# Two equivariant message-passing layers on a graph, with normalized node rows

A Trainium2 kernel in Tile, and a series of changes to it. Each change is traced through the code, then its result is given.

`windowed` walks `NT` batches of up to four tiles of 128 edges. GpSimd gathers rows of `sh.table1` three batches ahead into rooms, TensorE writes edge factors into the four-bank PSUM tile `eb`, VectorE multiplies them into the rows in place, and TensorE sums the rows per node window through one-hot matrices. `count_links` builds counts of source and destination pairs on the side, and the second layer multiplies those counts by node rows held as `upper` and `lower`. Work on finished node blocks is entered by `at` into the lists `first`, `early`, `late` and `dve` with a step and a rank, and the main loop runs the lists at fixed points of each step. Tracked accesses to each tile give the waits between engines, and one manual dependency paces the gathers.

## The inputs

The reference program's inputs, by name, type and shape:

~~~text
x: float32 [1250, 512]
src: int32 [40000]
dst: int32 [40000]
edge_attr_3: float32 [40000, 3]
edge_weight: float32 [40000]
L0_gnn_W1: float32 [128, 128]
L0_gnn_b1: float32 [128]
L0_gnn_W2: float32 [20, 384]
L0_gnn_b2: float32 [384]
L0_gnn_W3: float32 [128, 384]
L0_gnn_b3: float32 [384]
L0_gnn_U: float32 [128, 128]
L0_gnn_V: float32 [128, 128]
L0_gnn_Wu1: float32 [256, 128]
L0_gnn_bu1: float32 [128]
L0_gnn_Wu2: float32 [128, 384]
L0_gnn_bu2: float32 [384]
~~~

## The kernel

This version passes the check below. Parts that the changes do not touch are left out, as marked.

~~~python
import itertools
import math
from contextlib import ExitStack
import numpy as np
import concourse.bass as bass
import concourse.tile as tile
from concourse import mybir
from concourse._compat import with_exitstack
F32 = mybir.dt.float32
F16 = mybir.dt.float16
BF16 = mybir.dt.bfloat16
F32R = mybir.dt.float32r
I32 = mybir.dt.int32
AF = mybir.ActivationFunctionType
ALU = mybir.AluOpType
AX = mybir.AxisListType
PSUM = bass.MemoryType.PSUM
P = 128
C = 128
V = 3 * C
R_CUT = 1.4415
N_RBF = 20
EPS = 1e-05
MAGIC = 12582912.0
TWO_PI = float(np.nextafter(np.float32(2.0 * math.pi), np.float32(0.0)))
NORM = 0.5 * math.sqrt(2.0 / R_CUT)
FEAT = 32
BIAS_ROWS = 65
CARRY = 4
CHUNK = 512
TPC = CHUNK // P
CPG = 4
SHARE = 16
MARGIN = 8
WIN = SHARE + 2 * MARGIN
GSPAN = CPG * SHARE
REACH = GSPAN - SHARE + WIN
KEPT = P - 2 * MARGIN
LOW = 256
PARTS = 5
PACK = 4096.0
REC = 8
GROUP = 4
LEAD = 3
LAG = 2
def by_component(ap):
    return ap.rearrange("p (k c) -> p k c", k=3)
# ... lines 48 to 71 left out
):
# ... lines 73 to 75 left out
    NB = -(-n_nodes // P)
    tail = n_nodes - (NB - 1) * P
    NCH = -(-n_edges // CHUNK)
    NGR = -(-NCH // CPG)
    NCP = NGR * CPG
# ... lines 81 to 86 left out
    const = ctx.enter_context(tc.tile_pool(name="const", bufs=1))
    fields = ctx.enter_context(tc.tile_pool(name="fields", bufs=1))
    sh.counts = fields.tile([P, NB, NGR * GSPAN + REACH - GSPAN], F16, name="counts")
# ... lines 90 to 94 left out
    front = front_scope.enter_context(tc.tile_pool(name="front", bufs=1))
    ps_front = front_scope.enter_context(tc.tile_pool(name="ps_front", bufs=1, space=PSUM))
# ... lines 97 to 108 left out
    def numbers(shape, pattern, base, step, name):
        t = const.tile(shape, F32, name=name)
        nc.gpsimd.iota(
            t, pattern=pattern, base=base, channel_multiplier=step,
            allow_small_or_imprecise_dtypes=True,
        )
        return t
    def load(engine, ap, shape, name):
        t = const.tile(shape, F32, name=name)
        engine.dma_start(t, ap)
        return t
    warm = const.tile([P, 1], F32, name="warm")
    nc.vector.memset(warm, 0.0)
    bias_f = front.tile([BIAS_ROWS - 1 + 32, V + 2 * C], F32, name="bias_f")
    nc.vector.memset(bias_f, 0.0)
    sh.nodes = const.tile([P, NB * width], F32, name="nodes")
# ... lines 125 to 130 left out
    dst_r = front.tile([NCP, CHUNK], I32, name="dst_r")
    nc.gpsimd.memset(dst_r[unfilled:, :], inside)
    diff = front.tile([P, P], I32)
# ... lines 134 to 137 left out
    sh.more = const.tile([P, 3 * size], F32, name="more")
# ... lines 139 to 142 left out
    def load_all_nodes(engine, cols):
        for b0 in range(1, NB - 1, 4):
            load_nodes(engine, sh, sh.xt, b0, min(b0 + 4, NB - 1), cols)
        for b in (0, NB - 1):
            load_nodes(engine, sh, sh.xt, b, b + 1, cols)
# ... lines 148 to 163 left out
    ident = const.tile([P, P], F32)
    nc.vector.tensor_scalar(ident, diff, 0.0, None, op0=ALU.is_equal)
    ones = const.tile([P, P], F32)
    nc.vector.memset(ones, 1.0)
    sh.ones_r = const.tile([BIAS_ROWS, P], BF16, name="ones_r")
    nc.vector.tensor_copy(sh.ones_r, ones[:BIAS_ROWS, :])
    share = front.tile([NCP, 1], F32)
# ... lines 171 to 173 left out
    w2_sb = const.tile([P, V + CARRY], F32)
# ... lines 175 to 187 left out
    sh.number = const.tile([P, 2 * P], F16, name="number")
# ... lines 189 to 192 left out
    sh.basis = const.tile([P, TPC * CPG, FEAT], F32, name="basis")
    nc.gpsimd.memset(sh.basis[:, :, N_RBF:], 0.0)
    nc.gpsimd.memset(sh.basis[:, :, N_RBF], 1.0)
    sh.node_x = const.tile([P, width], F32, name="node_x")
    nc.gpsimd.memset(sh.node_x, 0.0)
    sh.ones, sh.ident, sh.lane, sh.part, sh.half_n = ones, ident, lane, part, half_n
    sh.carried = fields.tile([P, NGR, TPC * CPG, CARRY], F32, name="carried")
    sh.attr, sh.local = sh.carried[:, :, :, :3], sh.carried[:, :, :, 3]
    sh.weight = fields.tile([P, NGR, TPC * CPG], F32, name="weight")
    sh.src_i = fields.tile([P, NGR, TPC * CPG], I32, name="src_i")
    sh.src_f = fields.tile([P, NGR, TPC * CPG], F32, name="src_f")
    sh.table1 = tc.dram_tile([NB * P, V + 2 * C], F32, name="table1")
    sh.table2 = tc.dram_tile([NB * P, width], F32, name="table2")
    def by_tile(ps, t, col, per, to, bufs=2):
        tp = ps.tile([P, TPC, P], F32, name="tp", bufs=bufs)
# ... lines 208 to 215 left out
    sh.h_t = const.tile([C, NB * P], F32, name="h_t")
    by_block = sh.h_t.rearrange("c (b p) -> c b p", p=P)
    def turn_s(blocks):
        tp = ps_front.tile([P, 4 * P], F32, name="xs", bufs=2)
# ... lines 220 to 222 left out
        s_t = front.tile([C, 4 * P], F32, name="s_t", bufs=3)
        nc.scalar.copy(s_t[:, :n], tp[:, :n])
        return s_t[:, :n]
    def inner_layer(s_t, blocks):
        step = blocks[1] - blocks[0]
        hp = ps_front.tile([C, 4 * P], F32, name="pp", bufs=4)[:, : len(blocks) * P]
# ... lines 229 to 233 left out
    sh.bias = const.tile([BIAS_ROWS, V + 2 * C], BF16, name="bias")
# ... lines 235 to 249 left out
    def make_rows(blocks):
        for b in blocks:
            pp = ps_front.tile([P, 4 * P], F32, name="pp", bufs=4)[:, :V]
            nc.tensor.matmul(pp, sh.ones_r, sh.bias[:, :V], start=True, stop=False)
            nc.tensor.matmul(pp, by_block[:, b, :], sh.w3_sb, start=False, stop=True)
            table_row(nc, sh, pp, b, places_of_rows[b])
# ... lines 256 to 261 left out
    row_i = front.tile([P, 1], I32)
    nc.vector.tensor_copy(row_i, part)
    nc.vector.tensor_scalar(row_i, row_i, -WIN, None, op0=ALU.bitwise_and)
    place = front.tile([P, 3], F32)
    nc.vector.tensor_copy(place[:, 2:3], row_i)
    own = front.tile([P, 1], F32, name="own")
# ... lines 268 to 279 left out
    sh.sel = const.tile([P, 2, P], F32, name="sel")
# ... lines 281 to 284 left out
    local_r = front.tile([NCP, CHUNK], F32)
    nc.vector.tensor_scalar(local_r, dst_r, share, None, op0=ALU.subtract)
    ends = front.tile([NCP, 2], F32)
# ... lines 288 to 291 left out
    misses = front.tile([NCP, 1], F32)
# ... lines 293 to 296 left out
    missed_i = fields.tile([1, 1], I32)
    missed = ps_front.tile([1, 1], F32)
# ... lines 299 to 325 left out
def places(sh, b):
    low = MARGIN if b == 0 else 0
    return low, min(P, sh.n_nodes + MARGIN - b * P), b * P - MARGIN + low
def by_sixteen(n):
    whole = n // 16 * 16
    return [(first, end) for first, end in ((0, whole), (whole, n)) if end > first]
# ... lines 332 to 342 left out
def turns(nc, rbf, r, half_n, n):
    ratio = rbf.tile([P, n], F32, name="ratio")
    nc.vector.tensor_scalar(ratio, r, 1.0 / R_CUT, 1.0, op0=ALU.mult, op1=ALU.min)
    turn = rbf.tile([P, n, N_RBF + 1], F32, name="turn")
# ... lines 347 to 352 left out
    whole = rbf.tile([P, n, N_RBF + 1], F32, name="whole")
# ... lines 354 to 356 left out
def waves(nc, rbf, turn, n):
    wave = rbf.tile([P, n, N_RBF + 1], F32, name="wave")
    nc.scalar.activation(wave, turn, AF.Sin, scale=TWO_PI)
    return wave
def damp(nc, rbf, r, wave, basis, n):
    inv = rbf.tile([P, n], F32, name="inv")
    nc.vector.reciprocal(inv, r)
    nc.vector.scalar_tensor_tensor(inv, r, R_CUT, inv, op0=ALU.is_lt, op1=ALU.mult)
    cut = rbf.tile([P, n], F32, name="cut")
# ... lines 366 to 372 left out
def second_table(tc, sh):
    nc = tc.nc
    NB, width, x1, ident = sh.NB, sh.width, sh.x1, sh.ident
    with tc.tile_pool(name="upd1", bufs=1) as one, tc.tile_pool(
        name="upd2", bufs=1
    ) as two, tc.tile_pool(name="ps_upd", bufs=1, space=PSUM) as ps_upd:
        vu = one.tile([P, NB, V], F32)
        vv = one.tile([P, NB, V], F32)
# ... lines 381 to 384 left out
        for b in range(NB):
            tp = ps_upd.tile([P, 4, P], F32, name="tp", bufs=2)
            for i in range(4):
                nc.tensor.transpose(tp[:, i, :], x1[:, b, i * C : (i + 1) * C], ident)
            x_t = two.tile([P, 3, P], F32)
            nc.vector.tensor_copy(x_t, tp[:, :3, :])
            nc.scalar.copy(s_t[:, b, :], tp[:, 3, :])
            vu_p = ps_upd.tile([P, 3, C], F32)
            vut_p = ps_upd.tile([C, 3, P], F32)
# ... lines 394 to 400 left out
            vu_t = two.tile([C, 3, P], F32)
            nc.vector.tensor_copy(vu_t, vut_p)
            vv_p = ps_upd.tile([P, 3, C], F32)
# ... lines 404 to 407 left out
            square = two.tile([P, V], F32)
# ... lines 409 to 413 left out
        for b in range(NB):
            np_ = ps_upd.tile([P, P], F32, name="tp", bufs=2)
            nc.tensor.transpose(np_, length[:, b, :], ident)
            n_t = two.tile([C, P], F32)
            nc.vector.tensor_copy(n_t, np_)
            hp = ps_upd.tile([C, P], F32)
            nc.tensor.matmul(hp, sh.wu1_sb[:, 0, :], n_t, start=True, stop=False)
            nc.tensor.matmul(hp, sh.wu1_sb[:, 1, :], s_t[:, b, :], start=False, stop=True)
            h_t = two.tile([C, P], F32)
            nc.scalar.activation(h_t, hp, AF.Silu, bias=sh.bu1_sb)
            sp = ps_upd.tile([P, 2, C], F32)
# ... lines 425 to 428 left out
            s13 = two.tile([P, 2, C], F32)
            nc.vector.tensor_add(s13, sp, sh.bu2_sb)
            row = two.tile([P, width], F32)
# ... lines 432 to 436 left out
            prod = two.tile([P, V], F32)
            nc.vector.tensor_mul(prod, row[:, :V], vv[:, b, :])
            dot = two.tile([P, C], F32)
# ... lines 440 to 444 left out
def normalize(tc, sh, pool, row, y, low, high, node):
    nc = tc.nc
    stats = pool.tile([P, 6], F32, name="stats")
    nc.vector.bn_stats(stats, row)
    moments = pool.tile([P, 2], F32, name="moments")
    nc.vector.bn_aggr(moments, stats)
    scale = pool.tile([P, 1], F32, name="scale")
# ... lines 452 to 459 left out
def first_table(tc, sh):
    nc = tc.nc
    NB = sh.NB
    with tc.tile_pool(name="node1", bufs=1) as one, tc.tile_pool(
        name="node2", bufs=2
    ) as two, tc.tile_pool(name="ps_node", bufs=2, space=PSUM) as ps_node:
        s_t = one.tile([C, NB * P], F32)
        h_t = one.tile([C, NB * P], F32)
        for b0 in range(0, NB, 4):
            n = min(4, NB - b0)
            cols = slice(b0 * P, (b0 + n) * P)
            tp = ps_node.tile([P, 4 * P], F32)
# ... lines 472 to 474 left out
            hp = ps_node.tile([C, 4 * P], F32)
            nc.tensor.matmul(hp[:, : n * P], sh.w1_sb, s_t[:, cols], start=True, stop=True)
            nc.scalar.activation(h_t[:, cols], hp[:, : n * P], AF.Silu, bias=sh.b1_sb)
        for b in range(NB):
            pp = ps_node.tile([P, V], F32)
            nc.tensor.matmul(pp, sh.ones_r, sh.bias[:, :V], start=True, stop=False)
            nc.tensor.matmul(pp, h_t[:, b * P : (b + 1) * P], sh.w3_sb, start=False, stop=True)
            table_row(nc, sh, pp, b, two.tile([P, V + 2 * C], F32, name="row"))
# ... lines 483 to 490 left out
def windowed(tc, sh):
# ... lines 492 to 495 left out
    NP = NB * P
    BANK = 512
    EPG = TPC * CPG
    CASTS = 2
    assert NP == PARTS * LOW and P == 2 * GSPAN and WIN == 2 * SHARE and NGR == 2 * NB
    assert NB * width == 2 * CPG * (V + 2 * C)
    assert LOW == 2 * P and PARTS * REACH <= BANK and sh.n_nodes + MARGIN <= NP
    def lanes(g, i, j):
        c = g * CPG + j
        if c >= NCH:
            return 0
        n = CHUNK if c < NCH - 1 else last_rows
        return max(0, min(P, n - i * P))
    batches = [(g, i) for g in range(NGR) for i in range(TPC) if lanes(g, i, 0)]
    NT = len(batches)
    def tiles(g, i):
        return [j for j in range(CPG) if lanes(g, i, j)]
    def runs(g, i):
        out = []
        for j in tiles(g, i):
            if out and lanes(g, i, out[-1][-1]) == lanes(g, i, j):
                out[-1].append(j)
            else:
                out.append([j])
        return [(slice(js[0], js[-1] + 1), len(js), lanes(g, i, js[0])) for js in out]
    def group_rows(g):
        return max(j + 1 for j in range(CPG) if lanes(g, 0, j)) * WIN
    def last_tile(g, j):
        return max(i for i in range(TPC) if lanes(g, i, j))
    resid = tc.dram_tile([NP, width], F32, name="resid")
    spilled = tc.dram_tile([(NB + 2) * P, width], F32, name="spilled")
    counts = sh.counts
    by_group = counts.rearrange("s (p h) n -> s h p n", h=2)
    with tc.tile_pool(name="msg", bufs=4) as pool, tc.tile_pool(
        name="rbf", bufs=1
    ) as rbf, tc.manual_schedule(), ExitStack() as banks:
        number = sh.number
        turn = pool.tile([P, 2, N_RBF, EPG], F32, name="turn", bufs=1)
        upper, lower = (
            pool.tile([P, NB, width], F32R, name=name, bufs=1) for name in ("upper", "lower")
        )
        NE = NGR * EPG
        every = sh.weight.rearrange("p g t -> p (g t)")
        inv = pool.tile([P, V], F32, name="vv", bufs=1)[:, :NE]
        ratio = pool.tile([P, NE], F32, name="ratio", bufs=1)
        quarter = pool.tile([P, 1], F32, name="quarter", bufs=1)
        eps = pool.tile([P, 1], F32, name="eps", bufs=1)
        rooted = pool.tile([P, 1], F32, name="rooted", bufs=1)
        fade = pool.tile([P, NE], F32, name="fade", bufs=1)
        src_f = sh.src_f.rearrange("p g t -> p (g t)")
        low = pool.tile([P, NE], F32, name="low", bufs=1)
        worth, less = every, src_f
        magic = pool.tile([P, 2], F32, name="magic", bufs=1)
        column = pool.tile([P, NE, 2], F16, name="column", bufs=1)
        part = pool.tile([P, V], F32, name="square", bufs=1)[:, :NE]
        def ratios():
            nc.vector.tensor_scalar(ratio, every, 1.0 / R_CUT, 1.0, op0=ALU.mult, op1=ALU.min)
            nc.vector.memset(quarter, 0.25 * TWO_PI)
            nc.vector.memset(eps, EPS)
        def cosines():
            nc.scalar.activation(fade, ratio, AF.Sin, bias=quarter, scale=-0.5 * TWO_PI)
        def fades(part):
            if part == 0:
                nc.vector.reciprocal(inv, every)
                return
            nc.vector.scalar_tensor_tensor(inv, every, R_CUT, inv, op0=ALU.is_lt, op1=ALU.mult)
            nc.vector.tensor_scalar(fade, fade, NORM, NORM, op0=ALU.mult, op1=ALU.add)
            nc.vector.tensor_mul(fade, fade, inv)
        def floors(to, size):
            nc.vector.tensor_scalar(
                to, src_f, 1.0 / size, -0.5 + 0.5 / size, op0=ALU.mult, op1=ALU.add
            )
            nc.vector.tensor_scalar(to, to, MAGIC, MAGIC, op0=ALU.add, op1=ALU.subtract)
# ... lines 569 to 588 left out
        sums = {1: pool.tile([P, width], F32, name="sums_1", bufs=2)}
        def work():
            return ps_work.tile([P, BANK], F32, name="work")
# ... lines 592 to 595 left out
        def gather(t, behind=None):
            g, i = batches[t]
            rows_t = next(rooms)
            for j in tiles(g, i):
                n = lanes(g, i, j)
                got = nc.gpsimd.indirect_dma_start(
                    out=rows_t[:n, j, :],
                    out_offset=None,
                    in_=sh.table1,
                    in_offset=bass.IndirectOffsetOnAxis(
                        ap=sh.src_i[:n, g, i * CPG + j : i * CPG + j + 1], axis=0
                    ),
                )
                if behind is not None and j == 0:
                    tc.add_manual_dep(
                        got.ins, behind.ins.name, sync,
                        reason="so that rows come while PE is ahead of DVE",
                    )
            clear_rest(t, rows_t, nc.gpsimd)
            rows_of[t] = rows_t
        def make_turns(g, n, part):
            shape = [P, n, N_RBF, EPG]
            args = turn[:, :n].rearrange("p g n t -> p (g n t)")
            if part == 0:
                share = ratio[:, g * EPG : (g + n) * EPG].rearrange("p (g t) -> p g t", t=EPG)
                nc.vector.tensor_mul(
                    turn[:, :n], share[:, :, None, :].to_broadcast(shape),
                    sh.half_n[:, None, :, None].to_broadcast(shape),
                )
            elif part == 1:
                wholes[g] = rbf.tile([P, 2 * N_RBF * EPG], F32, name="whole")[:, : n * N_RBF * EPG]
# ... lines 627 to 635 left out
        def make_basis(g):
            nc.vector.tensor_mul(
                basis[:, :, :N_RBF],
                turn[:, (g + 1) % 2 if g else 0].rearrange("p n t -> p t n"),
                fade[:, g * EPG : (g + 1) * EPG, None].to_broadcast([P, EPG, N_RBF]),
            )
        def carry(g):
            nc.scalar.copy(basis[:, :, N_RBF + 1 : N_RBF + 1 + CARRY], sh.carried[:, g])
        def turn_basis(g):
            tp = work()
# ... lines 646 to 650 left out
            turned[g] = pool.tile([P, TPC, P], F32, name="basis_t", bufs=2)
            nc.scalar.copy(turned[g].rearrange("p i e -> p (i e)"), tp)
        def clear_rest(t, tile, engine=nc.vector):
            g, i = batches[t]
            for j in tiles(g, i):
                m = lanes(g, i, j)
                if m < P:
                    engine.memset(tile[m:, j], 0.0)
        def make_hot(t):
            hots[t] = pool.tile([P, CPG, WIN], F32, name="hot", bufs=2)
            spread[t] = pool.tile([P, CPG, 3, WIN], F32, name="spread", bufs=2)
            clear_rest(t, hots[t])
            clear_rest(t, spread[t])
            for js, n, m in runs(*batches[t]):
                shape = [m, n, WIN]
                nc.vector.tensor_tensor(
                    hots[t][:m, js, :],
                    lane[:m, None, :WIN].to_broadcast(shape),
                    eb[:m, js, V + 3 : V + 4].to_broadcast(shape),
                    op=ALU.is_equal,
                )
        def make_spread(t):
            for js, n, m in runs(*batches[t]):
                shape = [m, n, 3, WIN]
                nc.vector.tensor_mul(
                    spread[t][:m, js],
                    hots[t][:m, js, None, :].to_broadcast(shape),
                    eb[:m, js, V : V + 3, None].to_broadcast(shape),
                )
        def distances(t):
            g, i = batches[t]
            onehots[t] = pool.tile([P, CPG, P], F16, name="one", bufs=3)
            for j in tiles(g, i):
                e = g * EPG + i * CPG + j
                nc.scalar.activation(
                    onehots[t][:, j, :], number[:, :P], AF.Abs, bias=low[:, e : e + 1]
                )
        def mark_sources(t):
            g, i = batches[t]
            for j in tiles(g, i):
                e = g * EPG + i * CPG + j
                one = onehots[t][:, j, :]
                nc.scalar.activation(
                    one, one, AF.Relu, scale=less[:, e : e + 1], bias=worth[:, e : e + 1]
                )
        def edge_factors(t):
            g, i = batches[t]
            for j in tiles(g, i):
                rows = slice(j * FEAT, j * FEAT + N_RBF + 1 + CARRY)
                made = nc.tensor.matmul(
                    eb[:, j, : V + CARRY], turned[g][rows, i, :], sh.w2_sb[rows, :],
                    start=True, stop=True,
                )
            return made
        def messages(t):
            g, i = batches[t]
            msg = rows_of.pop(t)
            make_hot(t)
            for js, n, m in runs(g, i):
                nc.vector.tensor_mul(msg[:m, js, V:], msg[:m, js, V:], eb[:m, js, C:V])
            make_spread(t)
            for js, n, m in runs(g, i):
                nc.vector.tensor_mul(
                    msg[:m, js, :V].rearrange("p t (k c) -> p t k c", k=3),
                    msg[:m, js, :V].rearrange("p t (k c) -> p t k c", k=3),
                    eb[:m, js, None, :C].to_broadcast([m, n, 3, C]),
                )
            make_pair(t)
            msgs[t] = msg
        def make_pair(t):
            g, i = batches[t]
            pair = pool.tile([P, CPG, PARTS * WIN], F16, name="pair", bufs=2)
            for js, n, m in runs(g, i):
                e = g * EPG + i * CPG + js.start
                shape = [m, n, PARTS * WIN // 2, 2]
                nc.vector.tensor_tensor(
                    pair[:m, js, :].rearrange("p t (l h) -> p t l h", h=2),
                    number[:m, : PARTS * WIN].rearrange("p (l h) -> p l h", h=2)[
                        :, None
                    ].to_broadcast(shape),
                    column[:m, e : e + n, None, :].to_broadcast(shape),
                    op=ALU.is_equal,
                )
            pairs[t] = pair
        def add_messages(t):
            g, i = batches[t]
            if i == 0:
                aggs[g] = ps_sum.tile([P, width], F32, name="agg")
            agg, msg, js = aggs[g], msgs.pop(t), tiles(g, i)
            for j in js:
                nc.tensor.matmul(
                    agg[j * WIN : (j + 1) * WIN, :], hots[t][:, j, :],
                    msg[:, j, :width], start=(i == 0), stop=False, skip_group_check=True,
                )
            for c in range(3):
                for j in js:
                    nc.tensor.matmul(
                        agg[j * WIN : (j + 1) * WIN, c * C : (c + 1) * C],
                        spread[t][:, j, c, :], msg[:, j, width:],
                        start=False, stop=(i == last_tile(g, j) and c == 2),
                        skip_group_check=True,
                    )
        def count_links(t):
            g, i = batches[t]
            if i == 0:
                adjs[g] = ps_sum.tile([P, BANK], F32, name="adj")
            adj, one, pair, js = adjs[g], onehots.pop(t), pairs.pop(t), tiles(g, i)
            to = adj[:, : PARTS * REACH].rearrange("s (p n) -> s p n", n=REACH)
            for j in js:
                m = lanes(g, i, j)
                at = j * SHARE
                nc.tensor.matmul(
                    to[:, :, at : at + WIN], one[:m, j, :],
                    pair[:m, j, :].rearrange("e (p n) -> e p n", n=WIN),
                    start=(i == 0 and j == js[0]), stop=(i == last_tile(g, j)),
                    skip_group_check=True,
                )
        def close_group(g):
            agg, rows = aggs.pop(g), group_rows(g)
            if g % 2 == 0:
                assert rows == P
                sums[g] = pool.tile([P, width], F32, name="sums_0", bufs=1)
                nc.scalar.copy(sums[g], agg)
            else:
                if rows < KEPT:
                    assert rows == P - WIN
                    nc.vector.memset(sums[g][rows:KEPT, :], 0.0)
# ... lines 778 to 780 left out
            high = pool.tile([P, PARTS, REACH], F32, name="high", bufs=1)[:, :, : reach(g)]
            nc.scalar.activation(high, adj, AF.Identity, scale=1.0 / PACK, bias=magic[:, 0:1])
            both = pool.tile([P, 2, PARTS, REACH], F16, name="both", bufs=1)[:, :, :, : reach(g)]
            nc.scalar.activation(both[:, 1], high, AF.Identity, bias=magic[:, 1:2])
            boths[g] = both
            if g % 2 and g + 2 < NGR:
                assert rows == P
                sums[g + 2] = pool.tile([P, width], F32, name="sums_1", bufs=2)
                nc.scalar.copy(sums[g + 2][P - WIN :, :], agg[P - WIN :, :])
        def low_counts(g):
            both = boths[g]
            nc.vector.scalar_tensor_tensor(
                both[:, 0], both[:, 1], -PACK, links(g), op0=ALU.mult, op1=ALU.add
            )
            del adjs[g]
# ... lines 796 to 805 left out
        def reach(g):
            return tiles(g, 0)[-1] * SHARE + WIN
        def links(g):
            return adjs[g][:, : PARTS * REACH].rearrange("s (p n) -> s p n", n=REACH)[:, :, : reach(g)]
        x1s = {}
        blks = {}
        def sum_block(b, k):
            if k == 0:
                blks[b] = (
                    work() if b < NB - 1 else ps_sum.tile([P, BANK], F32, name="begun")
# ... lines 816 to 820 left out
        def fetch_nodes(b):
            if b == NB - 1:
                rows = sh.n_nodes + MARGIN - b * P
                nc.gpsimd.memset(node_x[rows // 32 * 32 :, :], 0.0)
            load_nodes(nc.sync, sh, node_x[:, None, :], b, b + 1, slice(0, width), b)
        def take_block(b):
            blk, xb = blks.pop(b), node_x
            x1 = pool.tile([P, width], F32, name="x1", bufs=2)
# ... lines 829 to 835 left out
        def keep_rest(b):
            both = sh.h_t[:, :width]
            nc.vector.tensor_add(both, x1s[b], node_x)
            if b == NB - 1:
                rest[b] = both
                return
            nc.sync.dma_start(resid[b * P : (b + 1) * P, :], both)
        upd = {}
        by_vector = NB - 2, NB - 1
        def turn_nodes(b):
            tp = work() if b < NB - 1 else ps_sum.tile([P, width], F32, name="agg")
# ... lines 847 to 850 left out
            x_t = pool.tile([P, 4, P], F32, name="x_t", bufs=1)
            nc.scalar.copy(x_t.rearrange("p i n -> p (i n)"), tp)
            upd[b] = [x_t]
        def times_u(b):
            x_t = upd[b][0]
            vu_p = work() if b < NB - 1 else ps_sum.tile([P, BANK], F32, name="adj")
# ... lines 857 to 863 left out
        def keep_vu(b):
            vu = pool.tile([P, V], F32, name="vu", bufs=1)
            nc.scalar.copy(vu, upd[b][1])
            upd[b][1] = vu
        def times_uv(b):
            x_t = upd[b][0]
            vv_p = work() if b < NB - 1 else ps_sum.tile([P, BANK], F32, name="begun")
# ... lines 871 to 874 left out
            square = pool.tile([P, V], F32, name="square", bufs=1)
            nc.scalar.activation(square, vv_p[:, :V], AF.Square)
            vv = vv_p[:, :V]
            if b < NB - 1:
                vv = pool.tile([P, V], F32, name="vv", bufs=1)
                nc.scalar.copy(vv, vv_p[:, :V])
            upd[b].extend((vv, square))
        def over_parts(out, flat, first):
            parts = flat.rearrange("p (c k) -> p k c", k=3)
            for k in range(3):
                lhs, rhs = (parts[:, k, :], ident) if first else (ident, parts[:, k, :])
                nc.tensor.matmul(out, lhs, rhs, start=(first and k == 0), stop=(k == 2))
        def add_parts(b):
            flat = upd[b].pop()
            total = pool.tile([P, C], F32, name="s1", bufs=1)
            nc.vector.tensor_reduce(
                total, flat.rearrange("p (c k) -> p c k", k=3), AX.X, ALU.add
            )
            upd[b].append(total)
# ... lines 894 to 901 left out
        def ready_root():
            nc.scalar.activation(rooted, quarter, AF.Sqrt)
        def root(b):
            tp = upd[b].pop()
            n_t = pool.tile([C, P], F32, name="n_t", bufs=1)
            nc.scalar.activation(n_t, tp[:, :P], AF.Sqrt)
            upd[b].append(n_t)
        def hidden(b):
            x_t, vu, vv, n_t = upd[b]
            hp = work()
            nc.tensor.matmul(hp[:, :P], sh.wu1_sb[:, 0, :], n_t, start=True, stop=False)
            nc.tensor.matmul(hp[:, :P], sh.wu1_sb[:, 1, :], x_t[:, 3, :], start=False, stop=True)
            upd[b] = [hp, vu, vv]
        def curve(b):
            hp = upd[b][0]
            h_t = pool.tile([C, P], F32, name="h_t", bufs=1)
            nc.scalar.activation(h_t, hp[:, :P], AF.Silu, bias=sh.bu1_sb)
            if b == NB - 1:
                keep_vu(b)
            upd[b] = upd[b][1:] + [h_t]
        def layer(out, h_t, h, stop):
            bias = sh.bias[:, V + h * C : V + (h + 1) * C]
            nc.tensor.matmul(out, sh.ones_r, bias, start=True, stop=False)
            nc.tensor.matmul(out, h_t, sh.wu2_sb[:, h, :], start=False, stop=stop)
        def factors(b):
# ... lines 927 to 937 left out
            s1 = pool.tile([P, C], F32, name="s1", bufs=1)
# ... lines 939 to 948 left out
        def dot_row(b):
            vu, vv, h_t, s1 = upd[b]
            prod = pool.tile([P, V], F32, name="square", bufs=1)
            nc.vector.tensor_mul(prod, x1s[b][:, :V], vv)
            upd[b] = [h_t, prod]
# ... lines 954 to 980 left out
        ACCS = 1 + 2 + CPG
        def accumulator(b):
            if b == ACCS + 1:
                return work()
            if b in (0, ACCS):
                return ps_sum.tile([P, width], F32, name="agg")
            if b in (1, ACCS + 2):
                return ps_sum.tile([P, BANK], F32, name="adj")
            if b == 2:
                return ps_sum.tile([P, BANK], F32, name="begun")
            return eb[:, b - 3, :]
        def five_rows():
            to = next(rooms)
            return to.rearrange("p h f -> p (h f)").rearrange("p (n f) -> p n f", f=width)
        def rows_from(ap, first, n):
            return ap[first * P : (first + n) * P, :].rearrange("(n p) f -> p n f", p=P)
        def load_begun(first):
            n = min(5, len(chains) - first)
            to = five_rows()
            nc.sync.dma_start(to[:, :n, :], rows_from(spilled, first, n))
            for k in range(n):
                partial.setdefault(row_order[first + k][0], []).append(to[:, k, :])
# ... lines 1003 to 1009 left out
        def add_begun(bs):
            for b in bs:
                for part in partial.pop(b):
                    behind_rows(nc.gpsimd.tensor_add(rest[b], rest[b], part))
        def behind_rows(made):
            if ended:
                tc.add_manual_dep(
                    made.ins, ended[0].ins.name, sync,
                    reason="so that DVE ends the last rows with no other engine at its ports",
                )
        casts = {}
        def cast_counts(copy, name, bufs, size, blocks):
            to = pool.tile([P, size, P], F32R, name=name, bufs=bufs)
# ... lines 1023 to 1043 left out
        def begin_out(chain, a):
            b, begin, end = chain
            if a == begin:
                accs[b] = ps_sum.tile([P, BANK], F32, name="begun")
            products(accs[b], b, a, a + 1, a == begin, a == end - 1)
            if a == end - 1:
                to = pool.tile([P, width], F32, name="begun", bufs=1)
# ... lines 1051 to 1053 left out
        def add_out(b, first, end):
            new = b not in accs
            if new:
                accs[b] = accumulator(b)
            products(accs[b], b, first, end, new, end == NB)
        ending = {}
        def end_out(b):
            row = rest.pop(b)
            nc.vector.tensor_add(row, row, accs.pop(b))
            stats = pool.tile([P, 6], F32, name="stats")
            nc.vector.bn_stats(stats, row)
            moments = pool.tile([P, 2], F32, name="moments")
            nc.vector.bn_aggr(moments, stats)
            scale = pool.tile([P, 2], F32, name="scale")
# ... lines 1068 to 1083 left out
        def store_out(b, queue):
            row = ending.pop(b)
            low, high, node = places(sh, b)
            for i, j in by_sixteen(high - low):
                queue.dma_start(sh.out[node + i : node + j, :], row[low + i : low + j, :])
# ... lines 1089 to 1092 left out
        def at(when, step, rank, fn, *args):
            when.setdefault(step, []).append((rank, fn, args))
# ... lines 1095 to 1103 left out
        for g in range(1, NGR, 2):
            base, n = 4 * g - 4, min(2, NGR - g)
            at(dve, max(0, base - 3), 4, make_turns, g, n, 0)
            at(dve, max(0, base - 2), 5, make_turns, g, n, 1)
            at(dve, base - 1 if base else 1, 6, make_turns, g, n, 2)
            at(dve, base + 1, 7, make_turns, g, n, 3)
            at(dve, base + 2, 5, make_basis, g)
            at(early, base + 2, 7, carry, g)
            at(first, base + 3, 1, turn_basis, g)
            if n > 1:
                at(dve, base + 3, 4, make_basis, g + 1)
                at(early, base + 3, 7, carry, g + 1)
                at(early, base + 5, 1, turn_basis, g + 1)
        begins, ends = [], {}
        for b in range(NB):
            begin = last_step[2 * b + 1] + 1
            begins.append(begin)
            if b < NB - 1:
# ... lines 1122 to 1124 left out
                links_at = (
                    (dve, 1, 1, take_block), (dve, 4, 3, keep_rest), (early, 3, 6, turn_nodes),
                    (early, 4, 1, times_u), (late, 4, 1, times_uv), (late, 5, 1, lengths),
                    (first, 6, 3, root), (late, 6, 1, hidden), (first, 7, 1, curve),
                    (late, 7, 1, factors), (dve, 8, 1, scale_row),
                    (dve, 9 if begin + 10 < NT else 8, 3, dot_row),
                )
                last = (early, 10, 6)
            else:
                at(late, begin - 2, 9, sum_block, b, 0)
                at(late, begin, 1, sum_block, b, 1)
                links_at = (
                    (dve, 0, 3, take_block), (dve, 1, 2, keep_rest), (early, 1, 6, turn_nodes),
                    (early, 2, 1, times_uv), (late, 2, 1, times_u), (late, 3, 1, lengths),
                    (first, 4, 3, root), (early, 4, 1, hidden), (first, 5, 1, curve),
                    (early, 5, 1, factors), (dve, 6, 1, scale_row),
                    (dve, 6, 1, dot_row),
                )
                last = (first, 7, 1)
            if b in by_vector:
                for step in (4, 8) if b < NB - 1 else (2, 6):
                    if b < NB - 1 and step == 4:
                        at(first, begin + step + 1, 0, add_parts, b)
                    else:
                        at(dve, begin + step, 4, add_parts, b)
            at(dve, begin - 3, 9, fetch_nodes, b)
            for when, step, rank, fn in links_at:
                at(when, begin + step, rank, fn, b)
            when, step, rank = last
            if begin + step < NT:
                ends[b] = end = begin + step
                at(when, end, rank, end_row, b)
                parts = (first, end + 1, 2), (dve, end + 3, 2)
            else:
                ends[b] = end = begin + min(step, 9)
                at(first, end, 1, end_row, b)
                parts = ((dve, end, 9),) * 2 if b < NB - 1 else ((dve, end - 1, 2),)
            if b == NB - 3:
                parts = parts[0], (dve, NT - 1, 9)
            if b == NB - 2:
                parts = parts[0], (dve, begins[b] + 10, 5)
            for k, (when, step, rank) in enumerate(parts):
                at(when, step, rank, part_row, b, k)
        chains = (
# ... lines 1169 to 1172 left out
        for b, _, end in row_order:
            begun[b] = end
        units = [(chain, a) for chain in chains for a in range(*chain[1:])]
        slots = (
            (0, early), (1, late), (2, late), (3, late), (4, early),
            (4, late), (5, late), (6, late), (7, early), (7, late),
        )
        after = 0
        free_slots = [(8 * c + step, when) for c in range(4, NB) for step, when in slots]
        for chain, a in units:
            ready = max(ends[a] + 4, last_step[2 * chain[0] + 1] + 4, after)
            while free_slots[0][0] < ready:
                free_slots.pop(0)
            step, when = free_slots.pop(0)
            if a == chain[1]:
                block = (a, chain[2], chain[0], 1)
                at(dve, step - 1, 9, cast_counts, nc.scalar.copy, "cast", CASTS, NB - 1, [block])
            at(when, step, 8, begin_out, chain, a)
            after = step + 1 if a == chain[2] - 1 else step
        at(early, NT, 1, ready_root)
        at(dve, NT - 4, 2, load_rest, 0)
        for step, first_row in zip((NT - 2, NT - 1, NT + 1), range(0, len(chains), 5), strict=True):
            at(dve, step, 8, load_begun, first_row)
        at(dve, NT, 8, load_rest, 5)
        for step, bs in ((NT, (0, 1)), (NT + 1, (3, 2))):
            at(dve, step, 10, add_begun, bs)
        at(first, ends[NB - 1], 8, add_begun, (4, 5, 6))
        at(first, ends[NB - 1], 10, add_begun, (7,))
        old = NB - 1
        soonest = (4, 5, 6, 3, 0)
# ... lines 1203 to 1209 left out
        for when, step, n in spare:
            for b, a in itertools.islice(left, n):
                at(when, NT + step, 7, add_out, b, a, a + 1)
        assert next(left, None) is None
        copy = nc.gpsimd.tensor_copy
        at(
            dve, NT + 2, 8, cast_counts, copy, "cast_last", 1, NB + 2,
            [(old, NB, 0, NB), (begun[ACCS], old, ACCS, 1)],
        )
        for when, step, rank, bs in (
            (dve, NT - 2, 9, (4, 5)), (dve, NT - 2, 9, (6, 3, 0)), (first, ends[NB - 1], 0, (1, 2)),
            (first, ends[NB - 1], 9, (old,)), (first, ends[NB - 1], 11, (ACCS + 1,)),
        ):
            blocks = [(begun.get(b, 0), old, b, 1) for b in bs]
            by = nc.scalar.copy if bs == (1, 2) else copy
            at(when, step, rank, cast_counts, by, "cast", CASTS, NB - 1, blocks)
        def run(when, step):
            for _, fn, args in sorted(when.get(step, []), key=lambda task: task[0]):
                fn(*args)
        att_r, wgt_r = sh.att_r, sh.wgt_r
        def turn_u():
            tp = work()
            nc.tensor.transpose(tp[:, :C], sh.u_sb, ident)
            ut = pool.tile([C, P], F32, name="n_t", bufs=1)
            nc.scalar.copy(ut, tp[:, :C])
            upd["ut"] = ut
        def make_uv():
            tp = work()
            nc.tensor.matmul(tp[:, :C], upd.pop("ut"), sh.v_sb, start=True, stop=True)
            nc.scalar.copy(uv_sb, tp[:, :C])
        at(late, 1, 1, turn_u)
        at(late, 2, 1, make_uv)
        def turn_weights():
            sh.by_tile(ps_rows, wgt_r, 0, 1, sh.weight)
        def turn_attr(k):
            sh.by_tile(ps_rows, att_r, k, 3, sh.attr[:, :, :, k])
        uv_sb = pool.tile([C, C], F32, name="uv", bufs=1)
        with tc.tile_pool(name="ps_rows", bufs=1, space=PSUM) as ps_rows:
# ... lines 1248 to 1261 left out
        ps_work = banks.enter_context(tc.tile_pool(name="ps_work", bufs=1, space=PSUM))
        ps_sum = banks.enter_context(tc.tile_pool(name="ps_sum", bufs=1, space=PSUM))
        eb = ps_work.tile([P, CPG, BANK], F32, name="eb")
        turn_basis(0)
        distances(0)
        mark_sources(0)
        ahead = 3
        for t in range(min(ahead, NT)):
            gather(t)
        edge_factors(0)
        for t in range(max(*first, *early, *late, *dve) + 1):
            if t < NT:
                messages(t)
# ... lines 1275 to 1279 left out
            if t + 1 < NT:
                made = edge_factors(t + 1)
            if t + ahead < NT:
                gather(t + ahead, made if t + ahead < NT - 2 else None)
            run(late, t)
            run(dve, t)
        assert NB == ACCS + 3
        soon_out = 0, 3, 4
        for k, rows in enumerate((upper, lower)):
            for b in soon_out:
                nc.tensor.matmul(
                    accs[b], casts[old, b], rows[:, old, :], start=False, stop=(k == 1)
                )
        order = (0, 3, 4, 1, 2, 5, 6, ACCS, old, ACCS + 1)
# ... lines 1294 to 1307 left out
def general(tc, sh):
    with ExitStack() as ctx:
        _general(ctx, tc, sh)
def _general(ctx, tc, sh):
# ... lines 1312 to 1320 left out
    EP = max(p for p in range(1, P + 1) if n_edges % p == 0)
    EJ = n_edges // EP
    NG = n_edges // (GROUP * P) + NB
    NT = NG * GROUP
    edges = ctx.enter_context(tc.tile_pool(name="edges", bufs=1))
    sh.bu2_sb = edges.tile([P, 2, C], F32, name="bu2_sb")
# ... lines 1327 to 1337 left out
    sort_pool = sort_scope.enter_context(tc.tile_pool(name="sort", bufs=1))
    dst_i = sort_pool.tile([EP, EJ], I32)
    nc.sync.dma_start(dst_i, sh.dst.rearrange("(p j) -> p j", p=EP))
    src_e = sort_pool.tile([EP, EJ], I32)
    nc.sync.dma_start(src_e, sh.src.rearrange("(p j) -> p j", p=EP))
    attr_e = sort_pool.tile([EP, EJ, 3], F32)
# ... lines 1344 to 1347 left out
    before = edges.tile([P, P], F32)
    diff = sort_pool.tile([P, P], I32)
    nc.gpsimd.iota(diff, pattern=[[1, P]], base=0, channel_multiplier=-1)
    nc.vector.tensor_scalar(before, diff, 0.0, None, op0=ALU.is_gt)
    ones = sort_pool.tile([P, EJ], F32)
    nc.vector.memset(ones, 1.0)
    group_no = edges.tile([P, NG], F32)
# ... lines 1355 to 1362 left out
    slots = edges.tile([P, NT, REC], F32)
# ... lines 1364 to 1367 left out
    blk_i = sort_pool.tile([EP, EJ], I32)
    nc.vector.tensor_scalar(blk_i, dst_i, 7, None, op0=ALU.logical_shift_right)
    low_i = sort_pool.tile([EP, EJ], I32)
    nc.vector.tensor_scalar(low_i, dst_i, P - 1, None, op0=ALU.bitwise_and)
    rec_e = sort_pool.tile([EP, EJ, REC], F32)
# ... lines 1373 to 1379 left out
    upto = sort_pool.tile([EP, NB, EJ], F32)
# ... lines 1381 to 1385 left out
    total = sort_pool.tile([EP, NB], F32)
    nc.vector.tensor_copy(total, upto[:, :, EJ - 1])
    start = edges.tile([P, NB], F32)
    end = edges.tile([P, NB], F32)
    first = sort_pool.tile([EP, NB], F32)
    with tc.tile_pool(name="ps_sort", bufs=1, space=PSUM) as ps_sort:
        rows_before = ps_sort.tile([EP, NB], F32)
        nc.tensor.matmul(rows_before, before[:EP, :EP], total, start=True, stop=True)
        count = ps_sort.tile([P, NB], F32)
        nc.tensor.matmul(count, ones[:EP, :P], total, start=True, stop=True)
        groups_i = edges.tile([P, NB], I32)
# ... lines 1397 to 1400 left out
        groups = edges.tile([P, NB], F32)
# ... lines 1402 to 1413 left out
    slot = sort_pool.tile([EP, EJ], F32)
    nc.vector.tensor_reduce(slot, upto.rearrange("p b j -> p j b"), AX.X, ALU.add)
    slot_i = sort_pool.tile([EP, EJ], I32)
    nc.vector.tensor_copy(slot_i, slot)
    tile_i = sort_pool.tile([EP, EJ], I32)
    nc.vector.tensor_scalar(tile_i, slot_i, 7, None, op0=ALU.logical_shift_right)
    lane_i = sort_pool.tile([EP, EJ], I32)
    nc.vector.tensor_scalar(lane_i, slot_i, P - 1, None, op0=ALU.bitwise_and)
    row_i = sort_pool.tile([EP, EJ], I32)
# ... lines 1423 to 1434 left out
    keep = edges.tile([P, NG], F32)
# ... lines 1436 to 1440 left out
    last_f = edges.tile([P, NB], F32)
    nc.vector.tensor_scalar(last_f, end, -1.0, float(P), op0=ALU.add, op1=ALU.mult)
    last_i = edges.tile([P, NB], I32)
# ... lines 1444 to 1447 left out
    for st in scatters:
        tc.add_manual_dep(got.ins, st.ins.name, sync, reason="it reads all edges' records")
    src_i = edges.tile([P, NT], I32)
    nc.vector.tensor_copy(src_i, slots[:, :, 5])
    basis = edges.tile([P, NT, FEAT], F32)
    nc.gpsimd.memset(basis[:, :, N_RBF:], 0.0)
    nc.gpsimd.memset(basis[:, :, N_RBF], 1.0)
    NQ = 8
    TQ = NT // NQ
    with tc.tile_pool(name="rbf", bufs=2) as rbf:
# ... lines 1458 to 1461 left out
    def edge_sums(table, sums, begin, finish, add, pool, ps_agg):
# ... lines 1463 to 1465 left out
        def close_group(g):
            total_g = pool.tile([P, width], F32, name="total_g", bufs=4)
# ... lines 1468 to 1472 left out
        for step in range(NT + LAG):
            t = step
            if t < NT:
                rows_t = pool.tile([P, wide], F32, name="rows_t", bufs=3)
# ... lines 1477 to 1483 left out
                hots[t] = pool.tile([P, P], F32, name="hot", bufs=4)
                nc.vector.tensor_scalar(hots[t], lane, slots[:, t, 4:5], None, op0=ALU.is_equal)
            t = step - LAG
            if t >= 0:
                g, i = divmod(t, GROUP)
                if i == 0:
                    aggs[g] = ps_agg.tile([P, width], F32, name="agg")
# ... lines 1491 to 1496 left out
        for b in range(NB):
            block = pool.tile([P, width], F32, name="block", bufs=4)
# ... lines 1499 to 1505 left out
    with tc.tile_pool(name="msg", bufs=4) as pool, tc.tile_pool(
        name="ps_agg", bufs=2, space=PSUM
    ) as ps_agg, tc.tile_pool(name="ps_eb", bufs=4, space=PSUM) as ps_eb, tc.tile_pool(
        name="ps_bt", bufs=2, space=PSUM
    ) as ps_bt, tc.manual_schedule():
        basis_t, ebs, msgs = {}, {}, {}
        def turn_basis(g):
            tp = ps_bt.tile([P, P], F32, name="tp")
            nc.tensor.transpose(
                tp, basis[:, g * GROUP : (g + 1) * GROUP, :].rearrange("p t f -> p (t f)"), ident
            )
            basis_t[g] = pool.tile([P, P], F32, name="basis_t")
            nc.scalar.copy(basis_t[g], tp)
        def edge_factors(t):
            g, i = divmod(t, GROUP)
            if i == 0 and g + 1 < NG:
                turn_basis(g + 1)
            ebs[t] = ps_eb.tile([P, V], F32, name="eb")
            rows = slice(i * FEAT, i * FEAT + N_RBF + 1)
            nc.tensor.matmul(
                ebs[t], basis_t[g][rows, :], sh.w2_sb[rows, :V], start=True, stop=True
            )
        def begin1(t, rows_t):
# ... lines 1529 to 1531 left out
            msg = pool.tile([P, V + 2 * C], F32, name="msg")
            nc.vector.tensor_mul(msg[:, V:], rows_t[:, V:], eb[:, C:])
            along = pool.tile([P, V], F32, name="along")
# ... lines 1535 to 1545 left out
        def finish1(t):
            msg, along = msgs.pop(t)
            nc.vector.tensor_add(msg[:, :V], msg[:, :V], along)
            return msg[:, : V + C]
# ... lines 1550 to 1561 left out
    with tc.tile_pool(name="fin", bufs=3) as pool, tc.tile_pool(
        name="ps_fin", bufs=2, space=PSUM
    ) as ps_agg:
        nc.vector.tensor_add(xt, xt, x1)
        def add2(b, block):
            nc.vector.tensor_add(x1[:, b, :], xt[:, b, :], block)
            n = P if b < NB - 1 else sh.tail
            y = pool.tile([P, width], F32, name="y")
            normalize(tc, sh, pool, x1[:, b, :], y, 0, n, b * P)
# ... lines 1571 to 1573 left out
_INS = [
# ... lines 1575 to 1578 left out
_OUTS = [((1250, 512), "float32")]
def kernel(**inputs):
# ... lines 1581 to 1584 left out
    for name in _INS:
        a = np.ascontiguousarray(inputs[name])
        arrays[f"in_{name}_dram"] = a
        args.append(
            nc.dram_tensor(
# ... lines 1590 to 1592 left out
    for i, (shape, dtype) in enumerate(_OUTS):
        args.append(
            nc.dram_tensor(
# ... lines 1596 to 1603 left out
~~~

## The check

Each version is built for the chip and then run in the instruction-level simulator with its race detector on. The run must end, and the outputs must be finite and agree with the reference within bounds. A version can fail by a data race (a PSUM bank conflict among them), a semaphore race, a deadlock, NaN or inf, wrong values, a read of memory that it has not written, or a refusal by the build. The simulator fills memory that was never written with NaN and refuses most reads of bytes that still belong to an earlier tile. Tile gives a tile its slot at its first write; tiles of one tag take their slots in the order in which the code first writes them, while other ready work may be reordered; a deadlock over slots is found when the kernel is built.

## Change 1, to the kernel above

~~~diff
--- before.py
+++ after.py
@@ -609,7 +609,7 @@
                 if behind is not None and j == 0:
                     tc.add_manual_dep(
                         got.ins, behind.ins.name, sync,
-                        reason="so that rows come while PE is ahead of DVE",
+                        reason="so that rows come once DVE has read a batch's factors",
                     )
             clear_rest(t, rows_t, nc.gpsimd)
             rows_of[t] = rows_t
@@ -710,13 +710,14 @@
                 nc.vector.tensor_mul(msg[:m, js, V:], msg[:m, js, V:], eb[:m, js, C:V])
             make_spread(t)
             for js, n, m in runs(g, i):
-                nc.vector.tensor_mul(
+                made = nc.vector.tensor_mul(
                     msg[:m, js, :V].rearrange("p t (k c) -> p t k c", k=3),
                     msg[:m, js, :V].rearrange("p t (k c) -> p t k c", k=3),
                     eb[:m, js, None, :C].to_broadcast([m, n, 3, C]),
                 )
             make_pair(t)
             msgs[t] = msg
+            return made
         def make_pair(t):
             g, i = batches[t]
             pair = pool.tile([P, CPG, PARTS * WIN], F16, name="pair", bufs=2)
@@ -1271,16 +1272,16 @@
         edge_factors(0)
         for t in range(max(*first, *early, *late, *dve) + 1):
             if t < NT:
-                messages(t)
+                read = messages(t)
             run(first, t)
             if 1 <= t <= NT:
                 add_messages(t - 1)
                 count_links(t - 1)
             run(early, t)
             if t + 1 < NT:
-                made = edge_factors(t + 1)
+                edge_factors(t + 1)
             if t + ahead < NT:
-                gather(t + ahead, made if t + ahead < NT - 2 else None)
+                gather(t + ahead, read if t + ahead < NT - 2 else None)
             run(late, t)
             run(dve, t)
         assert NB == ACCS + 3
~~~

The change makes `messages` return its last `tensor_mul` that reads `eb`, and places `gather(t + ahead)` behind that instruction where it stood behind the last matmul of `edge_factors(t + 1)`. Two things are to be checked: whether the wait on `read` can always be met without a cycle, and whether writes to `rows_t` still follow every earlier read of that room.

`batches` admits only pairs with `lanes(g, i, 0)`, so `runs(g, i)` is never empty and `messages(t)` always binds `made`. `t + ahead < NT` implies `t < NT`, so `read` belongs to the same step. That multiplication needs `eb` from `edge_factors(t)` and rows from `gather(t)`, both called in an earlier step or before the loop. Except for the last two batches, gathered with `None`, `gather(t + 3)` waits for batch t, `gather(t)` for batch t - 3, and the chain ends at batches 0, 1 and 2, gathered with `behind=None`. Every edge points to an instruction that stands earlier in the code, so no circle closes.

`msg = rows_of.pop(t)` is the room itself. Its readers are the multiplications of `messages(t)` and, one step later, the matmuls of `add_messages(t)`. `gather` keeps its place after `add_messages(t - 1)` and before `run(dve, t)`, so `next(rooms)` hands out rooms in the passing kernel's order, with `five_rows` included. Tracked accesses make each write wait for the room's earlier readers, and `add_manual_dep` only adds an edge to those.

Verdict: it passes the check.

Result: the version passed the check.

## Change 2, to the kernel above

~~~diff
--- before.py
+++ after.py
@@ -1154,7 +1154,7 @@
             if begin + step < NT:
                 ends[b] = end = begin + step
                 at(when, end, rank, end_row, b)
-                parts = (first, end + 1, 2), (dve, end + 3, 2)
+                parts = (first, end + 1, 2), (dve, end + 1, 6)
             else:
                 ends[b] = end = begin + min(step, 9)
                 at(first, end, 1, end_row, b)
@@ -1180,7 +1180,7 @@
         after = 0
         free_slots = [(8 * c + step, when) for c in range(4, NB) for step, when in slots]
         for chain, a in units:
-            ready = max(ends[a] + 4, last_step[2 * chain[0] + 1] + 4, after)
+            ready = max(ends[a] + 2, last_step[2 * chain[0] + 1] + 4, after)
             while free_slots[0][0] < ready:
                 free_slots.pop(0)
             step, when = free_slots.pop(0)
~~~

The change schedules the second `part_row` call of most blocks at `end + 1` with rank 6, and lets chain units start from `ends[a] + 2`. Two things are to be checked: whether `upper` and `lower` hold block `a` before `begin_out` multiplies by it, and whether each user of the `begun` bank in `ps_sum` is done before the next one's first write.

For a block before `NB - 3`, `part_row` with `k = 0` runs in `first` of `end + 1`, and with `k = 1` in `dve` of `end + 1`. `begin_out` for block `a` runs in `early` or `late` of step `ends[a] + 2` or later, so both calls stand earlier in the code. Here `NB` is 10, `NGR` is 20 and `NT` is 80. Blocks from `NB - 3` on get their last part no earlier than `dve` of step 79, behind the last slot, `late` of 8·9 + 7 = 79. The passing kernel's chains therefore hold none of them.

`after` becomes `step + 1` where `a == chain[2] - 1`, so the next chain first writes the `begun` bank in a later step than the one that finishes the chain before. Each unit takes the first free slot from `ready` on, and no `ready` has grown, so by induction no unit moves later. `sum_block` for `NB - 1`, at rank 9 of `late`, `times_uv` for `NB - 1` and `accumulator(2)` keep their places behind the chains.

Verdict: it passes the check.

Result: the version passed the check.

## Change 3, on top of change 1

~~~diff
--- before.py
+++ after.py
@@ -717,7 +717,6 @@
                 )
             make_pair(t)
             msgs[t] = msg
-            return made
         def make_pair(t):
             g, i = batches[t]
             pair = pool.tile([P, CPG, PARTS * WIN], F16, name="pair", bufs=2)
~~~

The change removes `return made` from `messages`, so `read` is `None` and every `gather` call receives `None` as `behind`. Two things are to be checked: whether `gather` accepts `None` at every step without touching `behind.ins`, and whether the indirect DMA into `rows_t` is ordered after the last reads of that room with no manual dependency.

`messages` now ends at `msgs[t] = msg`, so `read = messages(t)` binds `None`, and `read if t + ahead < NT - 2 else None` is `None` on either branch. In `gather` the only use of `behind.ins` stands under `if behind is not None and j == 0:`. The three calls before the loop and the last two inside it take that path in the version it starts from, so every call is accepted and none adds an edge.

The indirect DMA writes `rows_t[:n, j, :]`. Batch t - 2's room is read by the multiplications of `messages(t - 2)` and the matmuls of `add_messages(t - 2)`, both called before `gather(t + 3)`. Tracked accesses put waits on those readers. The Trainium skill's page "DMA: Bandwidth & Descriptors" places such a wait on the issuing sequencer, before dispatch.

The removed edge led to a multiplication of batch t, whose room `add_messages(t)` still reads in step t + 1. That edge could not free a room, so it only set the pace of the gathers.

Verdict: it passes the check.

Result: the version passed the check.
